# A change to a kernel

A Trainium2 kernel in raw Bass. Each change is traced through the code before it is run; then its result is given, and at the end why.

## The inputs

The reference program's inputs, by name, type and shape:

~~~text
L0_attn_x: float32 [1, 2048, 128]
L0_attn_w_qkv: float32 [128, 16, 192]
L0_attn_w_out: float32 [16, 64, 128]
L0_ffn_Wr: float32 [8, 128]
L0_ffn_br: float32 [8]
L0_ffn_W1: float32 [8, 512, 128]
L0_ffn_b1: float32 [8, 512]
L0_ffn_W2: float32 [8, 128, 512]
L0_ffn_b2: float32 [8, 128]
L0_c: float32 [1, 128]
L0_wmod: float32 [128, 768]
~~~

## The kernel

This version passes the check below. Parts that the changes do not touch are left out, as marked.

~~~python
from collections import deque, namedtuple
from contextlib import ExitStack
import concourse.bass as bass
from concourse import mybir
ALU = mybir.AluOpType
ACT = mybir.ActivationFunctionType
AX = mybir.AxisListType
F32 = mybir.dt.float32
F32R = mybir.dt.float32r
I32 = mybir.dt.int32
P = 128
BANK = 512
RING = 4
TURN_BANKS = 3
QG = 256
PAIRS = 8
GROUPS = 8
CHUNKS = 4
PT_SLOTS = 12
PV_BATCH = 11
SCORE_LEAD = 1.4
SCORE_TILES = 20.0
TAKE_ACT = -400.0
TAKE_DVE = 0.0
ADD_DVE = 0.0
PROJ_LEAD = 1
WEIGHTS_FIRST = 5
LN_EPS = 1e-5
MASKED = -2.38e38
LOWEST = -3.4e38
MOD_MIN = 0.25
HOP = 60.0
DRAIN = 180.0
DOUBLING = 3600.0
PUT = 3600.0
GET = 4800.0
PUTS = 4
SQUARE = 32
NEVER = 1e18
Step = namedtuple("Step", "kind key bank use")
def tiles_of(g):
    return 2 * g + 2
def chunks(g):
    return (tiles_of(g) + 3) // 4
def piece(g, r, c):
    tiles = 2 * g + r // 2 + 1
    starts = list(range(0, tiles, BANK // P)) + [tiles]
    if tiles > 1 and tiles % (BANK // P) == 1:
        starts[-2] -= 1
    return starts[c] * P, (starts[c + 1] - starts[c]) * P
def group_before(p, g, n=1):
    i = p * GROUPS + g - n
    return (i // GROUPS, i % GROUPS) if i >= 0 else None
class Plan:
    IN_RING = ("score", "out", "proj", "back")
    EMPTIES = {"top": "score", "lo": "proj", "value": "proj", "add": "out", "resid": "back"}
    def __init__(self):
        groups = [(p, g) for p in range(PAIRS) for g in range(GROUPS)]
        scores = [(p, g, r, c) for p, g in groups for r in range(4) for c in range(chunks(g))]
        turns = [(p, g, j) for p, g in groups for j in range(tiles_of(g))]
        parts = [(p, c) for p in range(PAIRS) for c in range(CHUNKS)]
        splits = [(p, c, j) for p, c in parts for j in range(2)]
        ends = [(PAIRS - 1, c) for c in range(CHUNKS)]
        keys = dict(score=scores, turn=turns, pv=turns, out=parts,
                    proj=[(p, c, j) for p, c in parts for j in range(3)], back=ends,
                    top=scores, exp=[(p, g, r) for p, g in groups for r in range(4)], take=turns,
                    hi=splits, lo=splits, value=parts, sum=groups, norm=parts,
                    add=parts, resid=ends)
        self.turns = turns
        self.number = {key: i for i, key in enumerate(turns)}
        self.total = {kind: len(of) for kind, of in keys.items()}
        self.ahead = {kind: deque(of) for kind, of in keys.items()}
        self.done = {}
        self.uses = {}
# ... lines 75 to 93 left out
        self.sp = self.transfers()
        self.ring_uses = [len(range(b, len(self.uses), RING)) for b in range(RING)]
    KINDS = dict(pe=("score", "turn", "pv", "out", "proj", "back"),
                 act=("hi", "value", "take", "exp"),
                 dve=("norm", "sum", "lo", "add", "resid", "top", "take"))
    FIRST = dict(act=("hi", "value"), dve=("sum", "norm", "lo"))
    BIAS = dict(act=dict(take=TAKE_ACT), dve=dict(take=TAKE_DVE, add=ADD_DVE))
    def at(self, kind, *key):
        return self.done.get((kind, key), NEVER)
    def ring_free(self):
        u = len(self.uses)
        return self.emptied.get(u - RING, NEVER) if u >= RING else 0.0
    def ready(self, kind, key):
        at, p, g = self.at, key[0], key[1]
        if kind == "score":
            return max([self.ring_free(), at("lo", p, g // 2, 0)] +
                       [at("lo", p, c, 1) + DOUBLING for c in range(g // 2 + 1)])
        if kind == "turn":
            n = self.number[key]
            free = self.taken.get(n - TURN_BANKS, NEVER) if n >= TURN_BANKS else 0.0
            return max([free] + [at("exp", p, g, r) for r in range(0 if key[2] <= 2 * g else 2, 4)])
        if kind == "pv":
            past = group_before(p, g) if key[2] == 0 and g % 2 == 0 else None
            return max(at("take", *key), at("value", p, key[2] // 4), at("norm", past[0], past[1] // 2) if past else 0.0)
        if kind == "out":
            return max(at("norm", p, g), self.ring_free())
        if kind == "back":
            return max(at("add", p, g), self.ring_free())
        if kind == "proj":
            last = (("score", p - 1, 2 * g + 1, 3, chunks(2 * g + 1) - 1), ("score", p - 1, GROUPS - 1, 3, g),
                    ("pv", p - 1, GROUPS - 1, 4 * g + 3))[key[2]]
            return max(self.ring_free(), at(*last) if p else 0.0)
        if kind == "top":
            past = group_before(p, g, 2)
            k0, w = piece(g, key[2], key[3])
            behind = 0.0
            if past and k0 < tiles_of(past[1]) * P:
                behind = at("turn", past[0], past[1], min((k0 + w) // P, tiles_of(past[1])) - 1)
            return max(at("score", *key), behind)
        if kind == "exp":
            return at("top", p, g, key[2], chunks(g) - 1)
        if kind == "take":
            n = self.number[key]
            return max(at("turn", *key), at("pv", *self.turns[n - PT_SLOTS]) if n >= PT_SLOTS else 0.0)
        if kind == "sum":
            return max(at("exp", p, g, r) for r in range(4))
        if kind == "norm":
            return max(self.got(p, 2 * g), self.got(p, 2 * g + 1), at("pv", p, 2 * g + 1, 4 * g + 3),
                       at("out", p - 1, g) if p else 0.0)
        if kind == "value":
            return at("proj", p, g, 2)
        return at({"hi": "proj", "lo": "hi", "add": "out", "resid": "back"}[kind], *key)
    def get_from(self, p, g):
        before = p * CHUNKS + g // 2 - 2
        free = self.at("norm", before // CHUNKS, before % CHUNKS) if before >= 0 else 0.0
        return max(self.at("sum", p, g) + PUT, free)
    def got(self, p, g):
        return self.get_from(p, g) + GET
    def transfers(self):
        steps = []
        for p in range(PAIRS):
            for c in range(CHUNKS):
                steps.append((self.at("lo", p, c, 1), "keys", (p, c)))
            for g in range(GROUPS):
                steps.append((self.at("sum", p, g), "put", (p, g)))
                steps.append((self.get_from(p, g), "get", (p, g)))
            if p + 1 < PAIRS:
                steps.append((self.at("lo", p, 1, 1) + HOP, "qkv_weights", (p + 1,)))
                steps.append((max(self.at("lo", p, 2, 1), self.at("out", p - 1, CHUNKS - 1) if p else 0.0) + HOP,
                              "out_weights", (p + 1,)))
        order = [Step(kind, key, 0, 0) for _, kind, key in sorted(steps)]
        begun = [0, 0]
        for s in order:
            if s.kind in ("put", "get"):
                begun[s.kind == "get"] += 1
                assert begun[0] - begun[1] <= PUTS
        return order
    def bank_of(self, kind, *key):
        u = self.uses[kind, key]
        return u % RING, u // RING
    def took(self, kind, key, engine):
        whole = kind in ("turn", "pv", "take") and key[2] <= 2 * key[1]
        if engine == "pe":
            columns = self.mode == "pv"
            if kind == "pv":
                return (432.0 if whole else 218.0) + (0.0 if columns else 142.0)
            switch = 97.0 if columns else 0.0
            if kind == "score":
                return 2 * (max(piece(*key[1:])[1], 2 * P) / 2.4 + 18.0) + switch + (0.0 if self.mode == "score" else 50.0)
            if kind == "turn":
                return (436.0 if whole else 218.0) + switch + (56.0 if columns else 0.0)
            return {"out": 862.0, "proj": 866.0, "back": 436.0}[kind] + switch
        if kind == "top":
            return piece(*key[1:])[1] / 0.96 + 245.0 + (165.0 if key[3] == chunks(key[1]) - 1 else 0.0)
        if kind == "exp":
            return 0.84 * (2 * key[1] + key[2] // 2 + 1) * P + 477.0
        if kind == "take":
            return 150.0 + (BANK if whole else QG) / (1.2 if engine == "act" else 0.96)
        return {"hi": 1190.0, "lo": 1384.0, "value": 580.0, "sum": 360.0, "norm": 690.0, "add": 690.0,
                "resid": 1950.0}[kind]
    def finish(self, kind, key, engine, end):
        bank = use = 0
        if kind in self.IN_RING:
            u = self.uses[kind, key] = len(self.uses)
            bank, use = u % RING, u // RING
        self.done[kind, key] = end + HOP + (DRAIN if engine == "pe" else 0.0)
        if engine == "pe":
            self.mode = kind
        if kind == "take":
            self.taken[self.number[key]] = end + HOP
        if kind in self.EMPTIES:
            filled = key + (2,) if kind == "value" else key
            self.emptied[self.uses[self.EMPTIES[kind], filled]] = end + HOP
        {"pe": self.pe, "act": self.act, "dve": self.dve}[engine].append(Step(kind, key, bank, use))
    def choose(self, engine, now, soon):
        for kind in self.FIRST[engine]:
            if soon.get(kind, NEVER) <= now:
                return kind
        bias = self.BIAS[engine]
        able = [(t + bias.get(kind, 0.0), kind) for kind, t in soon.items() if t <= now]
        return min(able)[1] if able else None
    def tiles_to(self, place):
        if place >= NEVER:
            return NEVER
        p, g = divmod(int(place), GROUPS)
        return p * GROUPS * (GROUPS + 1) + g * (g + 1) + (place - int(place)) * tiles_of(g)
    def choose_pe(self, now, soon):
        def able(kind):
            return soon.get(kind, NEVER) <= now
        def place(kind, steps_in):
            if not self.ahead[kind]:
                return NEVER
            key = self.ahead[kind][0]
            return key[0] * GROUPS + key[1] + steps_in(key)
# ... lines 228 to 230 left out
        for key in self.ahead["pv"]:
# ... lines 232 to 234 left out
        due = NEVER
        if self.ahead["proj"]:
            p, c, _ = self.ahead["proj"][0]
            due = p * GROUPS + 2 * c - score_at
        early = score_at - turn_at < SCORE_LEAD and self.tiles_to(score_at) - self.tiles_to(turn_at) < SCORE_TILES
        order = [("pv", self.mode == "pv"), ("proj", due <= PROJ_LEAD), ("pv", waiting >= PV_BATCH),
                 ("out", True), ("back", True), ("score", early), ("turn", True), ("score", True), ("pv", True),
                 ("proj", due <= PROJ_LEAD + 2)]
        for kind, wanted in order:
            if wanted and able(kind):
                return kind
        return None
def adaln_block(nc, x, w_qkv, w_out, Wr, br, W1, b1, W2, b2, c_in, wmod, out):
    _, S, E = x.shape
    _, H, D3 = w_qkv.shape
    D = D3 // 3
    NE, FF, _ = W1.shape
    T = S // P
    NC = S // BANK
    TPC = BANK // P
    FT = FF // P
    Q_SCALE = float(D) ** -0.5
    SLOTS = T + NE - 1
    CHOSEN = 4
    MEAN, RSTD, NUMBER, ROW = E, E + 1, E + 2, E + 3
    IN_SLOTS = 12
    NORMED = 4
    EXPERT = 2 * FF + FT + E
    assert E == P and D == 64 and Q_SCALE == 0.125 and FF == BANK
    plan = Plan()
    assert H == 2 * PAIRS and S == GROUPS * QG and NC == CHUNKS
    with ExitStack() as ctx:
        def sb(name, shape, dt=F32):
            return ctx.enter_context(nc.sbuf_tensor(name, shape, dt))
        def sem(name):
            return ctx.enter_context(nc.semaphore(name))
        x_sb = sb("x_sb", [P, T, ROW])
        hT = sb("hT", [P, S])
        q_split = [sb(f"q_split{h}", [P, S], F32R) for h in range(2)]
        k_split = [sb(f"k_split{h}", [P, 2, S], F32R) for h in range(2)]
        v_sb = sb("v_sb", [P, T, P])
        w_pair = sb("w_pair", [P, 2, 3, 2 * D])
        wo_pair = sb("wo_pair", [P, 2, E])
        probs = sb("probs", [P, 2, 4, S])
        pT = sb("pT", [P, PT_SLOTS, BANK])
        rinv_b = sb("rinv_b", [P, 2, BANK])
        oT = sb("oT", [P, S])
        accT = sb("accT", [P, S])
# ... lines 283 to 287 left out
        ident = sb("ident", [P, P])
        causal = sb("causal", [P, BANK])
        w1_rows = sb("w1_rows", [P, NE * FT, E])
        after = probs[:].rearrange("p a r s -> p (a r s)")
# ... lines 292 to 324 left out
        def sort_table(n, width):
            first = sort_end[0]
            sort_end[0] = first + n * width
            return sorting[:, first:first + n * width].rearrange("p (r c) -> p r c", c=width)
        logits = sort_table(T, NE)
        top = sb("top", [P, T])
        earlier = sort_table(1, P)[:, 0, :]
# ... lines 332 to 337 left out
        PAD_T, PAD_E = T // 2, NE // 2
# ... lines 339 to 351 left out
        spread_rows = nc.dram_tensor("spread_rows", [PAIRS * GROUPS, 4, P], F32).ap()
        x_sorted = nc.dram_tensor("x_sorted", [SLOTS * P, ROW], F32).ap()
        ps = ctx.enter_context(nc.psum_tensor("ps", [P, 8, BANK], F32))
# ... lines 355 to 358 left out
        ps_two = ps[:, 5:7, :]
        x_in = [sem(f"x_in{c}") for c in range(NC)]
        mod_in = sem("mod_in")
        late_in = sem("late_in")
        w2_in = sem("w2_in")
        small_turned = sem("small_turned")
        small_ready = sem("small_ready")
        ident_made = sem("ident_made")
        dve_chain = sem("dve_chain")
        c_exp_done = sem("c_exp_done")
# ... lines 369 to 378 left out
        bank_full = [sem(f"bank_full{b}") for b in range(RING)]
        bank_free = [sem(f"bank_free{b}") for b in range(RING)]
        hi_ready = sem("hi_ready")
        k_doubled = [sem(f"k_doubled{c}") for c in range(NC)]
        negmax_ready = sem("negmax_ready")
        rinv_set = sem("rinv_set")
# ... lines 385 to 400 left out
        numbered = sem("numbered")
        sort_made = sem("sort_made")
        scattered = sem("scattered")
        zero_made = sem("zero_made")
        zero_stored = sem("zero_stored")
        tile_read = [sem(f"tile_read{k}") for k in range(IN_SLOTS)]
        tile_normed = sem("tile_normed")
        x_summed = sem("x_summed")
        tile_turned = sem("tile_turned")
        tile_h_ready = sem("tile_h_ready")
        expert_copied = sem("expert_copied")
        hid_full = sem("hid_full")
        hid_ready = sem("hid_ready")
        y_full = sem("y_full")
        y_taken = sem("y_taken")
        y_stored = [sem(f"y_stored{k}") for k in range(4)]
        x_tiles = x.rearrange("a (t p) e -> p (a t) e", p=P)
        out_rows = out.rearrange("a s e -> (a s) e")
        w_qkv_pairs = w_qkv.rearrange("e (n h) d -> n e h d", h=2)
        w_out_pairs = w_out.rearrange("(n h) d e -> n (h d) e", h=2)
        tile_in = hT[:, 0:IN_SLOTS * ROW].rearrange("p (s c) -> p s c", s=IN_SLOTS)
        tile_hT = v_sb[:, 0:2, :]
        tile_y = v_sb[:, 4:8, :]
        hidT = oT[:].rearrange("p (s f n) -> p s f n", s=4, f=FT)
        x_normed = accT[:].rearrange("p (t d) -> p t d", t=T)
        tile_normal = accT[:, 0:NORMED * E].rearrange("p (s d) -> p s d", s=NORMED)
        tile_x = accT[:, NORMED * E:(NORMED + 2) * E].rearrange("p (s d) -> p s d", s=2)
        x_sorted_rows = x_sorted.rearrange("(i p) d -> p i d", p=P)
        x_sorted_tiles = x_sorted.rearrange("(i p) d -> i p d", p=P)
        def own_half(h):
            return slice(D * h, D * h + D)
        block = ctx.enter_context(nc.Block())
        @block.sync
        def _(sp):
            def load_pair(pair):
                for j in range(3):
                    sp.dma_start(w_pair[:, pair % 2, j, :].rearrange("e (h d) -> e h d", h=2),
                                 w_qkv_pairs[pair, :, :, j * D:(j + 1) * D]).then_inc(w_in[pair % 2], 16)
            def load_out(pair):
                sp.dma_start(wo_pair[:, pair % 2, :], w_out_pairs[pair]).then_inc(wo_in[pair % 2], 16)
            for c in range(NC):
                sp.dma_start(x_sb[:, TPC * c:TPC * c + TPC, 0:E],
                             x_tiles[:, TPC * c:TPC * c + TPC, :]).then_inc(x_in[c], 16)
                if c == 0:
                    sp.dma_start(c_col[:], c_in.rearrange("a e -> e a")).then_inc(mod_in, 16)
                    sp.dma_start(wmod_sb, wmod).then_inc(mod_in, 16)
            load_pair(0)
            load_out(0)
            sp.dma_start(w1_rows[:], W1.rearrange("e (f p) d -> p (e f) d", p=P)).then_inc(late_in, 16)
            sp.dma_start(b1_rows[:], b1.rearrange("e (f p) -> (e f) p", p=P)).then_inc(late_in, 16)
            sp.dma_start(wr_rows[:], Wr).then_inc(late_in, 16)
            sp.wait_ge(zero_made, 1)
            sp.dma_start(x_sorted_rows[:, :, 0:NUMBER],
                         zeros.unsqueeze(1).broadcast_to([P, SLOTS, NUMBER])).then_inc(zero_stored, 16)
            sp.dma_start(x_sorted_rows[:, :, NUMBER:ROW].bitcast(I32), spare_nos[:],
                         allow_slow_non_contiguous=True).then_inc(zero_stored, 16)
            sp.dma_start(br_b[:], br.rearrange("(a n) -> a n", a=1).broadcast_to([P, NE])).then_inc(late_in, 16)
            for s in plan.sp:
                p = s.key[0]
                if s.kind == "keys":
                    c = s.key[1]
                    k_bank, k_use = plan.bank_of("proj", p, c, 1)
                    sp.wait_ge(bank_free[k_bank], k_use + 1)
                    cols = slice(c * BANK, (c + 1) * BANK)
                    for h in range(2):
                        sp.dma_start(k_split[h][own_half(1 - h), :, cols].bitcast(F32),
                                     k_split[h][own_half(h), :, cols].bitcast(F32)).then_inc(k_doubled[c], 16)
                elif s.kind == "put":
                    g = s.key[1]
                    n = p * GROUPS + g
                    sp.wait_ge(rinv_ready, n + 1)
                    for a in range(P // SQUARE):
                        sp.dma_start(spread_rows[n, :, a * SQUARE:(a + 1) * SQUARE],
                                     rinv_rows[a * SQUARE:a * SQUARE + 4, n % PUTS, :]
                                     ).then_inc(spread_put[n % PUTS], 16)
                elif s.kind == "get":
                    g = s.key[1]
                    n, part = p * GROUPS + g, p * NC + g // 2
                    sp.wait_ge(spread_put[n % PUTS], 64 * (n // PUTS) + 64)
                    if part >= 2:
                        sp.wait_ge(o_ready, part - 1)
                    for h in range(2):
                        sp.dma_start(rinv_b[own_half(h), part % 2, QG * (g % 2):QG * (g % 2) + QG
                                            ].rearrange("p (u i) -> p u i", u=2),
                                     spread_rows[n:n + 1, h::2, :].broadcast_to([D, 2, P])
                                     ).then_inc(spread_in[part % 2], 16)
                elif s.kind == "qkv_weights":
                    if p >= 2:
                        v_bank, v_use = plan.bank_of("proj", p - 2, NC - 1, 2)
                        sp.wait_ge(bank_full[v_bank], v_use + 1)
                    load_pair(p)
                elif s.kind == "out_weights":
                    if p >= 2:
                        o_bank, o_use = plan.bank_of("out", p - 2, NC - 1)
                        sp.wait_ge(bank_full[o_bank], o_use + 1)
                    load_out(p)
            for c in range(NC):
                sp.wait_ge(k_doubled[c], 32 * PAIRS)
            sp.wait_ge(rows_turned, plan.total["turn"])
            sp.dma_start(w2_rows, W2.rearrange("e d f -> d e f")).then_inc(w2_in, 16)
            sp.dma_start(experts[:, :, 2 * FF + FT:EXPERT],
                         b2.rearrange("(a e) d -> a e d", a=1).broadcast_to([P, NE, E])).then_inc(w2_in, 16)
            sp.wait_ge(scattered, 16 * T)
            for k in range(SLOTS):
                if k >= IN_SLOTS:
                    old = k - IN_SLOTS
                    sp.wait_ge(y_stored[old % 4], 16 * (old // 4) + 16)
                sp.dma_start(tile_in[:, k % IN_SLOTS, :], x_sorted_tiles[k]).then_inc(tile_read[k % IN_SLOTS], 16)
            for k in range(4):
                sp.wait_ge(y_stored[k], 16 * len(range(k, SLOTS, 4)))
        @block.gpsimd
        def _(pool):
            nc.gpsimd.memset(ident[:], 0.0).then_inc(ident_made, 1)
            nc.gpsimd.memset(causal[:], 0.0).then_inc(ident_made, 1)
            nc.gpsimd.iota(expert_no[:], pattern=[[1, NE]], base=-NE, channel_multiplier=0,
                           allow_small_or_imprecise_dtypes=True).then_inc(ident_made, 1)
            nc.gpsimd.iota(steps_of_p[:], pattern=[[P, T]], base=0, channel_multiplier=0,
                           allow_small_or_imprecise_dtypes=True).then_inc(ident_made, 1)
            nc.gpsimd.iota(tile_nos[:], pattern=[[1, SLOTS]], base=0, channel_multiplier=0,
                           allow_small_or_imprecise_dtypes=True).then_inc(ident_made, 1)
            pool.wait_ge(ident_made, 5)
            nc.gpsimd.affine_select(out=ident[:], in_=ident[:], compare_op=ALU.not_equal, fill=1.0,
                                    base=0, pattern=[[-1, P]], channel_multiplier=1).then_inc(ident_made, 1)
            nc.gpsimd.affine_select(out=causal[:, BANK - P:], in_=causal[:, BANK - P:], compare_op=ALU.is_ge, fill=MASKED,
                                    base=0, pattern=[[-1, P]], channel_multiplier=1).then_inc(ident_made, 1)
            nc.gpsimd.iota(token_nos[:], pattern=[[P, T]], base=0, channel_multiplier=1,
                           allow_small_or_imprecise_dtypes=True).then_inc(ident_made, 1)
            nc.gpsimd.iota(spare_nos[:], pattern=[[P, SLOTS], [0, 1]], base=S, channel_multiplier=1,
                           allow_small_or_imprecise_dtypes=True).then_inc(zero_made, 1)
            pool.wait_ge(pv_done, plan.total["pv"])
            nc.gpsimd.memset(ones, 1.0).then_inc(sort_made, 1)
            pool.wait_ge(sort_made, 1)
            nc.gpsimd.affine_select(out=earlier, in_=ones, compare_op=ALU.is_ge, fill=0.0,
                                    base=-1, pattern=[[1, P]], channel_multiplier=-1).then_inc(sort_made, 1)
            pool.wait_ge(numbered, 1)
            pool.wait_ge(slots_ready, 1)
            pool.wait_ge(zero_stored, 32)
            for t in range(T):
                pool.indirect_dma_start(x_sorted, bass.IndirectOffsetOnAxis(slot[:, t:t + 1], 0),
                                        x_sb[:, t, :], None).then_inc(scattered, 16)
            for k in range(SLOTS):
                pool.wait_ge(y_taken, k + 1)
                numbers = tile_in[:, k % IN_SLOTS, NUMBER:ROW].bitcast(I32)
                pool.indirect_dma_start(out_rows, bass.IndirectOffsetOnAxis(numbers, 0), tile_y[:, k % 4, :], None,
                                        bounds_check=S - 1, oob_is_err=False).then_inc(y_stored[k % 4], 16)
        @block.tensor
        def _(pe):
            pe.wait_ge(silu_done, 1)
            for j in range(6):
                pe.matmul(ps_o[:, j:j + 1], wmod_sb[:, E * j:E * j + E], c_silu[:], start=True, stop=True)
            pe.matmul(ps_o[:, E:2 * E], c_silu[:].to_broadcast([P, P]), wmod_sb[:, 5 * E:6 * E],
                      start=True, stop=True).then_inc(mod_full, 1)
            def turn_tokens(base, tiles):
                for c in range(NC):
                    pe.wait_ge(norm_ready, base + c + 1)
                    if c >= 2:
                        pe.wait_ge(h_ready, base + c - 1)
                    for t in range(TPC):
                        m = pe.transpose(ps_two[:, c % 2, P * t:P * t + P], tiles[:, TPC * c + t, :], ident[:])
                    m.then_inc(turn_full, 1)
            pe.wait_ge(ident_made, 7)
            turn_tokens(0, x_normed)
            pe.wait_ge(h_ready, NC)
            for s in plan.pe:
                p, g = s.key[0], s.key[1]
                if s.kind == "proj":
                    c, j = s.key[1], s.key[2]
                    if c == 0 and j == 0:
                        pe.wait_ge(w_in[p % 2], 48 * (p // 2) + 48)
                    if s.use:
                        pe.wait_ge(bank_free[s.bank], s.use)
                    if j < 2:
                        pe.matmul(ps_ring[:, s.bank, :], w_pair[:, p % 2, j, :], hT[:, c * BANK:(c + 1) * BANK],
                                  start=True, stop=True).then_inc(bank_full[s.bank], 1)
                    else:
                        for t in range(TPC):
                            m = pe.matmul(ps_ring[:, s.bank, P * t:P * t + P],
                                          hT[:, (TPC * c + t) * P:(TPC * c + t + 1) * P],
                                          w_pair[:, p % 2, 2, :], start=True, stop=True)
                        m.then_inc(bank_full[s.bank], 1)
                elif s.kind == "score":
                    r, c = s.key[2], s.key[3]
                    if g % 2 == 0 and r == 0 and c == 0:
                        pe.wait_ge(k_doubled[g // 2], 32 * p + 32)
                        q_bank, q_use = plan.bank_of("proj", p, g // 2, 0)
                        pe.wait_ge(bank_free[q_bank], q_use + 1)
                    if s.use:
                        pe.wait_ge(bank_free[s.bank], s.use)
                    k0, w = piece(g, r, c)
                    w = max(w, 2 * P)
                    q0 = (2 * g + r // 2) * P
                    for part in range(2):
                        m = pe.matmul(ps_ring[:, s.bank, 0:w], q_split[r % 2][:, q0:q0 + P],
                                      k_split[r % 2][:, part, k0:k0 + w], start=(part == 0), stop=(part == 1))
                    m.then_inc(bank_full[s.bank], 1)
                elif s.kind == "turn":
                    j, n = s.key[2], plan.number[s.key]
                    if j == 0:
                        pe.wait_ge(exp_done, 4 * (p * GROUPS + g) + 4)
                    if n >= TURN_BANKS:
                        pe.wait_ge(turn_taken[n % TURN_BANKS], n // TURN_BANKS)
                    for r in range(0 if j <= 2 * g else 2, 4):
                        m = pe.transpose(ps_turn[:, n % TURN_BANKS, P * r:P * r + P],
                                         probs[:, g % 2, r, j * P:j * P + P], ident[:])
                    m.then_inc(rows_turned, 1)
                elif s.kind == "pv":
                    j, n = s.key[2], plan.number[s.key]
                    if j == 0 and g % 2 == 0 and p + g:
                        pe.wait_ge(o_ready, p * NC + g // 2)
                    if j % TPC == 0:
                        v_bank, v_use = plan.bank_of("proj", p, j // TPC, 2)
                        pe.wait_ge(bank_free[v_bank], v_use + 1)
                    pe.wait_ge(turn_taken[n % TURN_BANKS], n // TURN_BANKS + 1)
                    u0 = 0 if j <= 2 * g else 1
                    o_half = QG * (g % 2)
                    turned = pT[:, n % PT_SLOTS, :].rearrange("p (u h i) -> p u h i", u=2, h=2)
                    for h in range(2):
                        m = pe.matmul(ps_o[D * h:D * h + D, o_half + P * u0:o_half + QG], v_sb[:, j, D * h:D * h + D],
                                      turned[:, u0:2, h, :], start=(j == 0), stop=(j == 2 * g + 1),
                                      skip_group_check=True)
                    m.then_inc(pv_done, 1)
                elif s.kind == "out":
                    c = s.key[1]
                    if c == 0:
                        pe.wait_ge(wo_in[p % 2], 16 * (p // 2) + 16)
                    pe.wait_ge(o_ready, p * NC + c + 1)
                    if s.use:
                        pe.wait_ge(bank_free[s.bank], s.use)
                    pe.matmul(ps_ring[:, s.bank, :], wo_pair[:, p % 2, :], oT[:, c * BANK:(c + 1) * BANK],
                              start=True, stop=True).then_inc(bank_full[s.bank], 1)
                elif s.kind == "back":
                    c = s.key[1]
                    o_bank, o_use = plan.bank_of("out", p, c)
                    pe.wait_ge(bank_free[o_bank], o_use + 1)
                    pe.wait_ge(bank_free[s.bank], s.use)
                    for t in range(TPC):
                        m = pe.transpose(ps_ring[:, s.bank, P * t:P * t + P],
                                         accT[:, (TPC * c + t) * P:(TPC * c + t + 1) * P], ident[:])
                    m.then_inc(bank_full[s.bank], 1)
            pe.wait_ge(late_in, 16 * 4)
            pe.transpose(ps_five[:, 4, 0:NE * FT], b1_rows[:], ident[0:NE * FT, 0:NE * FT])
            pe.transpose(ps_five[:, 4, NE * FT:NE * FT + NE], wr_rows[:], ident[0:NE, 0:NE]).then_inc(small_turned, 1)
            for b in range(RING):
                pe.wait_ge(bank_free[b], plan.ring_uses[b])
            for b in range(TURN_BANKS):
                pe.wait_ge(turn_taken[b], len(range(b, plan.total["turn"], TURN_BANKS)))
            def turn_weights(first, end):
                for n in range(first, end):
                    if n == NE:
                        pe.wait_ge(w2_in, 32)
                    if n >= 4:
                        pe.wait_ge(w_copied, n - 3)
                    for f in range(FT):
                        e = n % NE
                        w_rows = w1_rows[:, e * FT + f, :] if n < NE else w2_rows[:, e, f * P:(f + 1) * P]
                        m = pe.transpose(ps_five[:, n % 4, P * f:P * f + P], w_rows, ident[:])
                    m.then_inc(w_turned, 1)
            turn_weights(0, WEIGHTS_FIRST)
            turn_tokens(NC, rows)
            pe.wait_ge(h_ready, 2 * NC)
            pe.wait_ge(small_ready, 1)
            for t in range(T):
# ... lines 663 to 670 left out
            def turn_tile(k):
                pe.wait_ge(tile_normed, k + 1)
                if k >= 2:
                    pe.wait_ge(tile_h_ready, k - 1)
                pe.transpose(ps_two[:, k % 2, 0:P], tile_normal[:, k % NORMED, :], ident[:]).then_inc(tile_turned, 1)
            def hidden(k):
                pe.wait_ge(tile_h_ready, k + 1)
                pe.wait_ge(expert_copied, k + 1)
                if k >= 2:
                    pe.wait_ge(hid_ready, k - 1)
                for f in range(FT):
                    m = pe.matmul(ps_five[:, k % 2, f * P:(f + 1) * P], chosen[:, k % CHOSEN, f * P:(f + 1) * P],
                                  tile_hT[:, k % 2, :], start=True, stop=True)
                m.then_inc(hid_full, 1)
            def output(k):
                pe.wait_ge(hid_ready, k + 1)
                if k >= 2:
                    pe.wait_ge(y_taken, k - 1)
                for f in range(FT):
                    m = pe.matmul(ps_five[:, 2 + k % 2, 0:E], hidT[:, k % 4, f, :],
                                  chosen[:, k % CHOSEN, FF + f * E:FF + (f + 1) * E], start=(f == 0),
                                  stop=(f == FT - 1))
                m.then_inc(y_full, 1)
# ... lines 694 to 703 left out
        def _(act):
            act.wait_ge(mod_in, 32)
            act.activation(c_exp[:], c_col[:], ACT.Exp, scale=-1.0).then_inc(c_exp_done, 1)
            def copy_weights(first, end):
                for n in range(first, end):
                    act.wait_ge(w_turned, n + 1)
                    at = 0 if n < NE else FF
                    act.copy(experts[:, n % NE, at:at + FF], ps_five[:, n % 4, :]).then_inc(w_copied, 1)
            def take_h(base, scale_col, bias_col):
                act.wait_ge(var_ready, base // NC + 1)
                act.activation(std[:], var_eps[:], ACT.Sqrt).then_inc(sqrt_done, 1)
                if base:
                    copy_weights(0, WEIGHTS_FIRST)
                act.wait_ge(mod_done, 1)
                for c in range(NC):
                    act.wait_ge(turn_full, base + c + 1)
                    act.activation(hT[:, c * BANK:(c + 1) * BANK], ps_two[:, c % 2, :], ACT.Identity,
                                   bias=mod[:, bias_col:bias_col + 1],
                                   scale=mod[:, scale_col:scale_col + 1]).then_inc(h_ready, 1)
            take_h(0, 6, 0)
            for s in plan.act:
                p, g = s.key[0], s.key[1]
                if s.kind == "hi":
                    c, j = s.key[1], s.key[2]
                    bank, use = plan.bank_of("proj", p, c, j)
                    act.wait_ge(bank_full[bank], use + 1)
                    for h in range(2):
                        dst = q_split[h] if j == 0 else k_split[h][:, 0, :]
                        m = act.mul(dst[own_half(h), c * BANK:(c + 1) * BANK], ps_ring[own_half(h), bank, :],
                                    Q_SCALE if j == 0 else 1.0)
                    m.then_inc(hi_ready, 1)
                elif s.kind == "value":
                    c = s.key[1]
                    bank, use = plan.bank_of("proj", p, c, 2)
                    act.wait_ge(bank_full[bank], use + 1)
                    act.copy(v_sb[:, TPC * c:TPC * c + TPC, :].rearrange("p t d -> p (t d)"),
                             ps_ring[:, bank, :]).then_inc(bank_free[bank], 1)
                elif s.kind == "exp":
                    r = s.key[2]
                    act.wait_ge(negmax_ready, 4 * (p * GROUPS + g) + r + 1)
                    row = probs[:, g % 2, r, 0:(2 * g + r // 2 + 1) * P]
                    act.activation(row, row, ACT.Exp, bias=neg_max[:, g, r:r + 1],
                                   accum_out=row_sum[:, g, r:r + 1]).then_inc(exp_done, 1)
                elif s.kind == "take":
                    j, n = s.key[2], plan.number[s.key]
                    act.wait_ge(rows_turned, n + 1)
                    if n >= PT_SLOTS:
                        act.wait_ge(pv_done, n - PT_SLOTS + 1)
                    lo = 0 if j <= 2 * g else QG
                    act.copy(pT[:, n % PT_SLOTS, lo:BANK],
                             ps_turn[:, n % TURN_BANKS, lo:BANK]).then_inc(turn_taken[n % TURN_BANKS], 1)
            take_h(NC, 7, 3)
            copy_weights(WEIGHTS_FIRST, 2 * NE)
            def modulate(k):
                act.wait_ge(tile_turned, k + 1)
                if k >= 2:
                    act.wait_ge(hid_full, k - 1)
                act.activation(tile_hT[:, k % 2, :], ps_two[:, k % 2, 0:P], ACT.Identity,
                               bias=mod[:, 3:4], scale=mod[:, 7:8]).then_inc(tile_h_ready, 1)
            def rectify(k):
                act.wait_ge(hid_full, k + 1)
                if k >= 4:
                    act.wait_ge(y_full, k - 3)
                for f in range(FT):
                    m = act.activation(hidT[:, k % 4, f, :], ps_five[:, k % 2, f * P:(f + 1) * P], ACT.Relu,
                                       bias=chosen[:, k % CHOSEN, 2 * FF + f:2 * FF + f + 1])
                m.then_inc(hid_ready, 1)
# ... lines 771 to 776 left out
        def _(dve):
            chained = [0]
            def link(ins):
                chained[0] += 1
                ins.then_inc(dve_chain, 1)
                dve.wait_ge(dve_chain, chained[0])
# ... lines 783 to 786 left out
            def take_stats(tiles, loads=None):
                for t in tiles:
                    if loads and t % TPC == 0:
                        dve.wait_ge(loads[t // TPC], 16)
                    m = dve.bn_stats(stats[:, t, :], x_sb[:, t, 0:E])
                link(m)
                for t in tiles:
                    m = dve.bn_aggr(mean_var[:, t, :], stats[:, t, :])
                link(m)
# ... lines 796 to 830 left out
            dve.wait_ge(mod_done, 1)
            dve.wait_ge(ident_made, 7)
            dve.memset(rinv[:], 1.0).then_inc(rinv_set, 1)
            dve.wait_ge(rinv_set, 1)
            for s in plan.dve:
                p, g = s.key[0], s.key[1]
                if s.kind == "lo":
                    c, j = s.key[1], s.key[2]
                    bank, use = plan.bank_of("proj", p, c, j)
                    dve.wait_ge(hi_ready, 2 * (p * NC + c) + j + 1)
                    cols = slice(c * BANK, (c + 1) * BANK)
                    for h in range(2):
                        whole = ps_ring[own_half(h), bank, :]
                        if j == 0:
                            m = dve.scalar_tensor_tensor(
                                out=q_split[h][own_half(1 - h), cols], in0=whole, scalar=Q_SCALE,
                                in1=q_split[h][own_half(h), cols].bitcast(F32), op0=ALU.mult, op1=ALU.subtract)
                        else:
                            m = dve.tensor_tensor(k_split[h][own_half(h), 1, cols], whole,
                                                  k_split[h][own_half(h), 0, cols].bitcast(F32), ALU.subtract)
                    m.then_inc(bank_free[bank], 1)
                elif s.kind == "top":
                    r, c = s.key[2], s.key[3]
                    n = chunks(g)
                    k0, w = piece(g, r, c)
                    bank, use = plan.bank_of("score", *s.key)
                    dve.wait_ge(bank_full[bank], use + 1)
                    past = group_before(p, g, 2)
                    if past and k0 < tiles_of(past[1]) * P and (r == 0 or (r == 2 and c == n - 1)):
                        over = min((k0 + w) // P, tiles_of(past[1])) - 1
                        dve.wait_ge(rows_turned, plan.number[past + (over,)] + 1)
                    row = probs[:, g % 2, r, k0:k0 + w]
                    highest = row_max[:, g, r, c:c + 1]
                    if c < n - 1:
                        dve.tensor_scalar(row, ps_ring[:, bank, 0:w], 1.0, LOWEST, ALU.mult, ALU.max,
                                          accum_out=highest).then_inc(bank_free[bank], 1)
                    else:
                        dve.tensor_tensor_reduce(row, ps_ring[:, bank, 0:w], causal[:, BANK - w:], 1.0, LOWEST,
                                                 ALU.add, ALU.max, highest).then_inc(bank_free[bank], 1)
                        dve.wait_ge(bank_free[bank], use + 1)
                        dve.tensor_reduce(neg_max[:, g, r:r + 1], row_max[:, g, r, 0:n], AX.X, ALU.max,
                                          negate=True).then_inc(negmax_ready, 1)
                elif s.kind == "sum":
                    dve.wait_ge(exp_done, 4 * (p * GROUPS + g) + 4)
                    n = p * GROUPS + g
# ... lines 876 to 879 left out
                    dve.transpose(rinv_rows[:, n % PUTS, :], rinv[:, n % PUTS, :]).then_inc(rinv_ready, 1)
                elif s.kind == "take":
                    j, n = s.key[2], plan.number[s.key]
                    dve.wait_ge(rows_turned, n + 1)
                    if n >= PT_SLOTS:
                        dve.wait_ge(pv_done, n - PT_SLOTS + 1)
                    lo = 0 if j <= 2 * g else QG
                    dve.tensor_copy(pT[:, n % PT_SLOTS, lo:BANK],
                                    ps_turn[:, n % TURN_BANKS, lo:BANK]).then_inc(turn_taken[n % TURN_BANKS], 1)
                elif s.kind == "norm":
                    c, part = s.key[1], p * NC + s.key[1]
                    dve.wait_ge(pv_done, plan.number[p, 2 * c + 1, 4 * c + 3] + 1)
                    dve.wait_ge(spread_in[part % 2], 64 * (part // 2) + 64)
                    if p:
                        o_bank, o_use = plan.bank_of("out", p - 1, c)
                        dve.wait_ge(bank_full[o_bank], o_use + 1)
                    dve.tensor_tensor(oT[:, c * BANK:(c + 1) * BANK], ps_o[:], rinv_b[:, part % 2, :],
                                      ALU.mult).then_inc(o_ready, 1)
                elif s.kind == "add":
                    c = s.key[1]
                    bank, use = plan.bank_of("out", p, c)
                    dve.wait_ge(bank_full[bank], use + 1)
                    part = accT[:, c * BANK:(c + 1) * BANK]
                    if p == 0:
                        dve.tensor_scalar(part, ps_ring[:, bank, :], gate_a[:, 0:1], None,
                                          ALU.mult).then_inc(bank_free[bank], 1)
                    else:
                        dve.scalar_tensor_tensor(out=part, in0=ps_ring[:, bank, :], scalar=gate_a[:, 0:1], in1=part,
                                                 op0=ALU.mult, op1=ALU.add).then_inc(bank_free[bank], 1)
                elif s.kind == "resid":
                    c = s.key[1]
                    bank, use = plan.bank_of("back", p, c)
                    dve.wait_ge(bank_full[bank], use + 1)
                    xs = x_sb[:, TPC * c:TPC * c + TPC, 0:E]
                    dve.tensor_tensor(xs, ps_ring[:, bank, :].rearrange("p (t d) -> p t d", t=TPC), xs, ALU.add).then_inc(bank_free[bank], 1)
                    dve.wait_ge(bank_free[bank], use + 1)
                    take_stats(range(TPC * c, TPC * c + TPC))
            for padded in upto_t:
# ... lines 918 to 973 left out
            def expert_of(k):
                return dve.value_load(tile_expert[0:1, k:k + 1], min_val=0, max_val=NE - 1)
            def copy_expert(expert, slot_no):
                dve.tensor_copy(chosen[:, slot_no:slot_no + 1, :],
                                experts[:, bass.ds(expert, 1), :]).then_inc(expert_copied, 1)
# ... lines 979 to 985 left out
            def normalise_tile(k):
                if k >= NORMED:
                    dve.wait_ge(tile_turned, k - NORMED + 1)
                dve.wait_ge(tile_read[k % IN_SLOTS], 16 * (k // IN_SLOTS) + 16)
                row = tile_in[:, k % IN_SLOTS, :]
                dve.tensor_scalar(tile_normal[:, k % NORMED, :], row[:, 0:E], row[:, MEAN:MEAN + 1],
                                  row[:, RSTD:RSTD + 1], ALU.subtract, ALU.mult).then_inc(tile_normed, 1)
# ... lines 993 to 1009 left out
_INS = ['L0_attn_x', 'L0_attn_w_qkv', 'L0_attn_w_out', 'L0_ffn_Wr', 'L0_ffn_br', 'L0_ffn_W1', 'L0_ffn_b1',
        'L0_ffn_W2', 'L0_ffn_b2', 'L0_c', 'L0_wmod']
_OUTS = [((1, 2048, 128), 'float32')]
def kernel(**inputs):
# ... lines 1014 to 1019 left out
    for name in _INS:
        a = _np.ascontiguousarray(inputs[name])
        arrays[f"in_{name}_dram"] = a
        args.append(nc.dram_tensor(f"in_{name}_dram", a.shape, _mybir.dt.from_np(a.dtype), kind="ExternalInput").ap())
    for i, (shape, dtype) in enumerate(_OUTS):
        dt = _mybir.dt.from_np(_np.dtype(dtype))
        args.append(nc.dram_tensor(f"out_{i}_dram", shape, dt, kind="ExternalOutput").ap())
# ... lines 1027 to 1031 left out
~~~

## The check

Each version is built for the chip and then run in the instruction-level simulator with its race detector on. The run must end, and the outputs must be finite and agree with the reference within bounds. A version can fail by a data race, a semaphore race, a deadlock, NaN or inf, wrong values, a read of memory that it has not written, or a refusal by the build. The simulator fills memory that was never written with NaN and refuses most reads of bytes that still belong to an earlier tile.

## Change 1, to the kernel above

~~~diff
--- before.py
+++ after.py
@@ -152,8 +152,6 @@
     def transfers(self):
         steps = []
         for p in range(PAIRS):
-            for c in range(CHUNKS):
-                steps.append((self.at("lo", p, c, 1), "keys", (p, c)))
             for g in range(GROUPS):
                 steps.append((self.at("sum", p, g), "put", (p, g)))
                 steps.append((self.get_from(p, g), "get", (p, g)))
@@ -457,15 +455,7 @@
             sp.dma_start(br_b[:], br.rearrange("(a n) -> a n", a=1).broadcast_to([P, NE])).then_inc(late_in, 16)
             for s in plan.sp:
                 p = s.key[0]
-                if s.kind == "keys":
-                    c = s.key[1]
-                    k_bank, k_use = plan.bank_of("proj", p, c, 1)
-                    sp.wait_ge(bank_free[k_bank], k_use + 1)
-                    cols = slice(c * BANK, (c + 1) * BANK)
-                    for h in range(2):
-                        sp.dma_start(k_split[h][own_half(1 - h), :, cols].bitcast(F32),
-                                     k_split[h][own_half(h), :, cols].bitcast(F32)).then_inc(k_doubled[c], 16)
-                elif s.kind == "put":
+                if s.kind == "put":
                     g = s.key[1]
                     n = p * GROUPS + g
                     sp.wait_ge(rinv_ready, n + 1)
@@ -494,8 +484,6 @@
                         o_bank, o_use = plan.bank_of("out", p - 2, NC - 1)
                         sp.wait_ge(bank_full[o_bank], o_use + 1)
                     load_out(p)
-            for c in range(NC):
-                sp.wait_ge(k_doubled[c], 32 * PAIRS)
             sp.wait_ge(rows_turned, plan.total["turn"])
             sp.dma_start(w2_rows, W2.rearrange("e d f -> d e f")).then_inc(w2_in, 16)
             sp.dma_start(experts[:, :, 2 * FF + FT:EXPERT],
@@ -527,6 +515,14 @@
                            allow_small_or_imprecise_dtypes=True).then_inc(ident_made, 1)
             nc.gpsimd.iota(spare_nos[:], pattern=[[P, SLOTS], [0, 1]], base=S, channel_multiplier=1,
                            allow_small_or_imprecise_dtypes=True).then_inc(zero_made, 1)
+            for pair in range(PAIRS):
+                for c in range(NC):
+                    k_bank, k_use = plan.bank_of("proj", pair, c, 1)
+                    pool.wait_ge(bank_free[k_bank], k_use + 1)
+                    cols = slice(c * BANK, (c + 1) * BANK)
+                    for h in range(2):
+                        nc.gpsimd.tensor_copy(k_split[h][own_half(1 - h), :, cols],
+                                              k_split[h][own_half(h), :, cols]).then_inc(k_doubled[c], 1)
             pool.wait_ge(pv_done, plan.total["pv"])
             nc.gpsimd.memset(ones, 1.0).then_inc(sort_made, 1)
             pool.wait_ge(sort_made, 1)
@@ -581,7 +577,7 @@
                 elif s.kind == "score":
                     r, c = s.key[2], s.key[3]
                     if g % 2 == 0 and r == 0 and c == 0:
-                        pe.wait_ge(k_doubled[g // 2], 32 * p + 32)
+                        pe.wait_ge(k_doubled[g // 2], 2 * p + 2)
                         q_bank, q_use = plan.bank_of("proj", p, g // 2, 0)
                         pe.wait_ge(bank_free[q_bank], q_use + 1)
                     if s.use:
~~~

### Trace

1. The diff, hunk by hunk.
- Hunk 1 (`transfers`): removes the "keys" steps from `plan.sp`.
- Hunk 2 (sync block): removes the "keys" branch, with its wait on `bank_free[k_bank]` and the two SBUF-to-SBUF DMAs on `k_split[h]` that incremented `k_doubled[c]` by 16 each.
- Hunk 3: removes the final `sp.wait_ge(k_doubled[c], 32 * PAIRS)`.
- Hunk 4 (gpsimd block): adds a loop over pair and c. It waits on `bank_free[k_bank]`, then issues two `nc.gpsimd.tensor_copy` from `own_half(h)` to `own_half(1 - h)` of `k_split[h]`, each incrementing `k_doubled[c]` by 1, without `.bitcast(F32)`.
- Hunk 5 (tensor block): the score wait becomes `2 * p + 2`.

2. Counts on `k_doubled[c]`. Each pair adds 2. For p = 0 the wait is 2, for p = 3 it is 8, for p = 7 it is 16, the final total. Can a later pair's increment meet an earlier wait? The copies of (p+1, c) wait for the "lo" of (p+1, c, 1), which follows the projection (p+1, c, 1) on TensorE. In `ready`, that projection needs `("score", p - 1, GROUPS - 1, 3, g)` of the previous pair, so it is placed after the score (p, 7, 3, c), far behind the wait at (p, 2c, 0, 0). Both increments now come from one engine, and the value 2p + 2 needs both. The count closes.

3. The moved wait on `bank_free[k_bank]`. The target `k_use + 1` is the increment of `m.then_inc(bank_free[bank], 1)` in the "lo" branch, which writes `k_split[h][own_half(h), 1, cols]` after `dve.wait_ge(hi_ready, ...)` has covered part 0. So the source bytes, both parts, are written before the copy. Can a later increment of that bank run past the waiter? Yes, the bank is reused by other projections, but each use is chained: TensorE waits on `bank_free[s.bank]` at `s.use`, and the emptying engine waits on `bank_full`. The increments of one bank are therefore totally ordered, and value `k_use + 1` is reached only by that "lo". The read is ordered by `pool.wait_ge(bank_free[k_bank], k_use + 1)`.

4. Order of the loop against deadlock. The loop runs (0,0), (0,1), (0,2), (0,3), (1,0) and on. The projections are taken from a deque built from `parts` in the same order. Does the copy for (p, c) wait on something that needs a later copy? The "lo" of (p, c, 1) depends on TensorE steps issued before it. The plan placed any score that needs `k_doubled[c']` after `at("lo", p, c', 1) + DOUBLING`, so such a "lo" came earlier in the plan and its copy is earlier in the loop. After (7,3) comes `pool.wait_ge(pv_done, plan.total["pv"])`, which the copies feed. The instructions before the loop (`ident_made`, `zero_made`) are issued ahead of it and lose nothing. No cycle forms.

5. Write after read on the destination. The copy for (p, c) overwrites `own_half(1 - h)` of chunk c, which the scores of pair p-1 read through `k_split[r % 2][:, part, k0:k0 + w]`. For group 7 there are 16 tiles, starts [0, 4, 8, 12, 16], so piece c covers columns 512c to 512c + 512, and the score (p-1, 7, 3, c) is the last reader. The projection follows it on TensorE, where the Trainium skill, TensorE: Matmul & The Clock Gate, states that matmuls complete in program order. The chain `bank_full`, `hi_ready`, `bank_free` then reaches the copy, so the overwrite is ordered.

6. Write after read on the source. The "hi" of (p+1, c) overwrites `own_half(h)`, which the copy for (p, c) reads. TensorE passed `pe.wait_ge(k_doubled[g // 2], 2 * p + 2)` before projecting (p+1, c, 1), and `act.wait_ge(bank_full[bank], use + 1)` carries that on. Closed by those two waits.

7. Neighbours on GpSimd. The two copies of one trip touch different tensors, `k_split[0]` and `k_split[1]`. Successive trips touch different columns, and the same columns of the next pair are separated by step 6. No copy reads what the previous GpSimd instruction wrote.

8. Removed waits. The final `sp.wait_ge(k_doubled[c], ...)` drained DMAs that no longer exist. The wait `sp.wait_ge(rows_turned, plan.total["turn"])` remains before `w2_rows` and `experts` are written, and every copy precedes the last score, hence the last turn. The removed "keys" wait gated later SP steps incidentally; "put", "get", "qkv_weights" and "out_weights" each keep their own waits. The `PUTS` assertion counts only put and get steps, whose order is unchanged.

9. Legality of the new operands. Both are SBUF, shape [64, 2, 512], so GpSimd touches no PSUM. For h = 0 the input is partitions 0-63 and the output 64-127; for h = 1 the reverse. Can a GpSimd copy shift partitions by 64? The Trainium skill, GPSIMD Engine Reference, says core k owns its 16 partitions for ordinary compute, but it states no refusal of differing start partitions. The skill's page on VectorE: DVE Perf Modes names the start-partition check for two SBUF inputs of `tensor_tensor` and similar; a copy has one input. Both starts, 0 and 64, are quadrant starts, and partitions come from dim 0 alone. The build rule for this shift is not stated, so this stays a risk and not a finding.

10. Dtype and values. The copy is float32r to float32r. The producers `act.mul(dst[...])` and `dve.tensor_tensor(k_split[h][own_half(h), 1, cols], ...)` already write through float32r views, so the stored values are already float32r values and a same-type copy reproduces them. The bitcast on the old DMA avoided a casting transfer; an engine copy has no such need. Whether GpSimd may read float32r, the Trainium skill does not say. The destination half for each chunk is written before the first score of group 2c, and the widened `w = max(w, 2 * P)` at g = 0 reads columns 0-255 of chunk 0, inside the copied 512.

11. Weighing. Semaphore counts, both write-after-read chains and deadlock all close on printed lines. The open points are builder acceptance of the 64-partition shift and of float32r on GpSimd, neither shown to be refused. The riskiest new access is the write to `k_split[h][own_half(1 - h), :, cols]` that the score matmuls read, closed by `pe.wait_ge(k_doubled[g // 2], 2 * p + 2)`. The forecast is a pass, with a build refusal as the main alternative.

Verdict before the run: it passes the check (chance of passing: 62 in 100).

### Result

The version failed with a data race.

~~~text
RaceCondition: Serialization hazard (Pool instruction with Q7 core 4 writing SBUF partitions 64-79 then Pool instruction with Q7 core 0 writing SBUF partitions 64-79): the earlier instruction is Pool instruction #14 and engine Pool is only synchronized with Pool instructions through #12 when the current instruction issues; two Q7 cores both reading, or both writing, the same 16 SBUF partitions at the same time can corrupt data and hang the Pool engine (seen on trn2 hardware). Make the Pool engine wait for the earlier instruction's completion before it issues the current one.
Earlier instruction:
I-738 :  PL Iota out=[dt.int32@spare_nos_set:[[23, 128], [1, 23]]] pattern=[[128, 23], [0, 1]] base=2048 channel_multiplier=1  update:S[zero_made]++1
Current instruction:
I-740 :  PL TensorCopy wait:S[bank_free1]>=1 out=[dt.float32r@k_split0_set+262144:[[4096, 64], [2048, 2], [1, 512]]] in=[dt.float32r@k_split0_set:[[4096, 64], [2048, 2], [1, 512]]]  update:S[k_doubled0]++1
~~~

## Trying a fix

Pool instruction #14 is the `spare_nos` iota on 128 partitions, where core 4 writes 64-79. The current instruction is the first copy: its output starts at partition 64, so core 0 writes 64-79. Pool order does not hold cores together. Pool itself waited only for `ident_made` at 5. The synchronization through #12 fits TensorE's wait at 7, which covers both `affine_select` calls and reaches the copy through `bank_free[k_bank]`; `token_nos` and `spare_nos` stay uncovered. The added copy loop set this off. The repair needs #14's completion before the loop, which `zero_made` gives; each core finishes `token_nos` first. One wait suffices: inside the loop core 0 serves 0-15 and 64-79 in both copies, likewise cores 1-3, and `pv_done` covers all copies before `ones`.

~~~diff
--- before.py
+++ after.py
@@ -516,4 +516,5 @@
             nc.gpsimd.iota(spare_nos[:], pattern=[[P, SLOTS], [0, 1]], base=S, channel_multiplier=1,
                            allow_small_or_imprecise_dtypes=True).then_inc(zero_made, 1)
+            pool.wait_ge(zero_made, 1)
             for pair in range(PAIRS):
                 for c in range(NC):
~~~

The wait puts the completion of the last full-width iota before the first copy, so no core 4 write can meet core 0 on partitions 64-79. `zero_made` has one increment, already issued, so no deadlock or count problem arises. The remaining risks are a fault hidden behind this one, such as float32r values on Pool, or a detector that wants `token_nos` waited for separately. Both seem less likely than a pass. Chance of passing: 85 in 100.

The patched version passed the check.

The run confirms that `pool.wait_ge(zero_made, 1)` clears the reported hazard, and that the copies need no further waits between them to pass the check; the patched version was not run on a chip. The patch cures the fault and keeps the change whole. It adds one ordering: the first copy issues only after the `spare_nos` iota has completed. "Pool itself waited only for `ident_made` at 5" leaves out the copy's own wait on `bank_free1`.

## Why change 1 failed

The deciding rule comes from the message: two Q7 cores must not both read, or both write, the same 16 partitions at once, whatever the tensor. The Trainium skill, GPSIMD Engine Reference, says consecutive Pool instructions are no barrier between cores.

In the passing kernel the doubling was a DMA and no printed Pool compute instruction shifted partitions. The message reports corruption and hangs seen on trn2; a chip was not run.

The trace in hindsight. Step 7 went wrong in what it concluded from two true sentences: "The two copies of one trip touch different tensors" and "No copy reads what the previous GpSimd instruction wrote." It assumed that Pool neighbours conflict only over shared bytes, and it never looked at the iota just before the loop. Its pass for the copies among themselves stands, but it needs a further reason: in all of them the same core serves the same partitions. Step 4 dismissed the earlier instructions as ones that "lose nothing", testing only deadlock.

Step 9 saw the 64-partition shift and cited core ownership, but ranked it only as a possible build refusal. A fixed map of core k to its own 16 partitions does not hold here, because the cores are counted from the operand's start partition. The printed code showed that `own_half(h)` and `own_half(1 - h)` start at different partitions, and that the last wait of Pool on its own semaphores before the copies was at 5, ahead of four more instructions.

Step 3 wrongly said the bank is reused "by other projections"; `IN_RING` also holds score, out and back. It also said that the emptying engine waits on `bank_full`, but the "lo" branch waits on `hi_ready`, and only the "hi" before it waited on `bank_full`; the order still holds. Step 11 rightly closed the counts, the write-after-read chains and deadlock, but it left only builder acceptance open and named the write to `k_split` that the score matmuls read as the riskiest access. The counts 2, 8, 16 in step 2 hold.

To carry over. When a change adds a GpSimd compute instruction whose operands start at a different partition from those of another GpSimd compute instruction, work out which Q7 core serves each 16 partitions in each instruction, counting from the operand's start. Wherever two cores would both read, or both write, the same 16, check that a wait covers the earlier instruction's completion, even when the tensors differ.
